# A change to a kernel

A Trainium2 kernel in raw Bass. Each change is traced through the code before it is run; then its result is given, and at the end why.

## The inputs

From the reference program:

~~~python
kernel_name = 'mk_gps_d2_gnn_r16_65ac3d'
~~~

The reference program's inputs, by name, type and shape:

~~~text
x: float32 [1250, 768]
src: int32 [21250]
dst: int32 [21250]
L0_gnn_W1: float32 [768, 768]
L0_gnn_a_src1: float32 [4, 192]
L0_gnn_a_dst1: float32 [4, 192]
L0_gnn_b1: float32 [768]
L0_gnn_W2: float32 [768, 768]
L0_gnn_a_src2: float32 [4, 192]
L0_gnn_a_dst2: float32 [4, 192]
L0_gnn_b2: float32 [768]
L0_mix_qkv_w: float32 [2304, 768]
L0_mix_qkv_b: float32 [2304]
L0_mix_proj_w: float32 [768, 768]
L0_mix_proj_b: float32 [768]
L0_mix_rf: float32 [256, 96]
L0_ffn_router_w: float32 [4, 768]
L0_ffn_router_b: float32 [4]
L0_ffn_w1: float32 [4, 768, 1536]
L0_ffn_b1: float32 [4, 1536]
L0_ffn_w2: float32 [4, 1536, 768]
L0_ffn_b2: float32 [4, 768]
L0_ffn_ln_g: float32 [768]
L0_ffn_ln_b: float32 [768]
L1_gnn_W1: float32 [768, 768]
L1_gnn_att_src1: float32 [768]
L1_gnn_att_dst1: float32 [768]
L1_gnn_b1: float32 [768]
L1_gnn_W2: float32 [768, 768]
L1_gnn_att_src2: float32 [768]
L1_gnn_att_dst2: float32 [768]
L1_gnn_b2: float32 [768]
L1_mix_Wq: float32 [768, 768]
L1_mix_bq: float32 [768]
L1_mix_Wk: float32 [768, 768]
L1_mix_bk: float32 [768]
L1_mix_Wv: float32 [768, 768]
L1_mix_bv: float32 [768]
L1_mix_Wo: float32 [768, 768]
L1_mix_bo: float32 [768]
L1_ffn_router_w: float32 [8, 768]
L1_ffn_w1: float32 [8, 128, 768]
L1_ffn_w2: float32 [8, 768, 128]
~~~

## The kernel

This version passes the check below. Parts that the changes do not touch are left out, as marked.

~~~python
import concourse.bass as bass
from concourse import mybir
from contextlib import ExitStack
F32 = mybir.dt.float32
BF16 = mybir.dt.bfloat16
U16 = mybir.dt.uint16
I32 = mybir.dt.int32
U32 = mybir.dt.uint32
ALU = mybir.AluOpType
ACT = mybir.ActivationFunctionType
AX = mybir.AxisListType.X
N, D = 1250, 768
T, NT = 125, 10
# ... lines 14 to 30 left out
H0, C0 = 4, 192
# ... lines 32 to 39 left out
def front(layer):
    if layer > 1:
        seq = [("h", (t, 0)) for t in range(NT)] + [("asrow", 0)]
        for t in range(NT):
            seq.append(("h", (t, 1)))
            seq += {3: [("rows", 0), ("step", 0)], 7: [("step", 1)]}.get(t, [])
        return seq
    if layer == 0:
# ... lines 48 to 65 stand in the diff
    def turned(stage, groups=range(3)):
        A.extend(("tr", stage, g, k) for g in groups for k in range(KD))
    def gat(layer):
        heads = H0 if layer < 2 else 1
        def rows(h):
            A.extend(("p", layer, h, i, q) for i in range(2) for q in range(3))
        for what, i in front(layer):
            if what == "h":
                A.append(("h", layer) + i)
            elif what in ("s", "turned_s"):
                A.append((what, i))
            elif what == "asrow":
                A.extend(("asrow", layer, i, q) for q in range(3))
            elif what == "rows":
                rows(i)
        if heads > 1:
            A.append(("pt", layer))
            V.extend(("acc", layer, h, b) for h in range(heads) for b in range(5))
        elif layer == 2:
            for g in range(5):
                V.extend((("acc", 2, g, 0), ("sum", g), ("acc", 2, g, 1), ("acc", 2, g, 2)))
        else:
            V.extend(("acc", layer, g, i) for g in range(5) for i in range(4))
    turned("ln0", range(5))
    keys = [("key", i) for i in range(NKEY)]
    def some_keys(n):
        for _ in range(n):
            V.append(keys.pop(0))
    for half in range(2):
        for t in range(NT):
            V.append(("v", t, half))
            some_keys(KEYS_BESIDE[half * NT + t])
    def qk(b):
        for i, x in enumerate("kq"):
            for c in range(3):
                V.append((x, b, c))
# ... lines 102 to 104 left out
    for h in range(MH):
        A.extend(("pk", h, i) for i in range(5))
        A.extend(("pq", h, m, c) for m in range(2) for c in range(3))
        V.append(("kv", h))
        if h in BLOCK_AFTER:
            qk(BLOCK_AFTER[h])
        V.extend(("num", h, i) for i in range(2))
# ... lines 112 to 128 stand in the diff
    for g in range(3):
        for k in range(KD):
            (A, V)[k % 2].append(("tr", "lnf", g, k))
    V.append(("logits",))
    for u in range(11):
        if u < 10:
            A.extend(("f1", u, i) for i in range(6))
        if u > 0:
            V.extend(("f2", u - 1, i) for i in range(4))
    turned("ln1", (0,))
    A.extend(("q1", m, 0) for m in range(KD))
    turned("ln1", (1, 2))
    A.extend(("q1", m, c) for c in (1, 2) for m in range(KD))
    V.extend(("k1", p, i) for p in range(5) for i in "bca")
    V.extend(("v1", t, half) for t in range(2) for half in range(2))
    V.extend(("v1", p, i) for p in range(1, 5) for i in "bca")
    V.extend(("kv1", i) for i in range(2))
    V.extend(("n1", t, i) for t in range(NT) for i in range(2))
    turned("mix1")
    V.extend(("proj1", t, half) for t in range(NT) for half in range(2))
# ... lines 149 to 151 left out
    A.extend(("g1", 0, i) for i in range(4))
    turned("lng", (2,))
    V.extend(("router", c) for c in range(3))
    V.append(("router_turned",))
    A.extend(("g1", 1, i) for i in range(4))
    V.append(("imp",))
    for c in range(6):
        if 1 < c < 5:
            A.extend(("g1", c, i) for i in range(4))
        if c == 0:
            V.append(("gates_turned",))
            V.extend(("gb", 0, i) for i in range(4))
        if c > 0:
            V.extend(("g2", c - 1, i) for i in (range(4) if c == 1 else "bca"))
    return V, A
def gps_kernel(nc, w, out):
    V_LIST, A_LIST = plan()
    V_AT = {name: i for i, name in enumerate(V_LIST)}
    A_AT = {name: i for i, name in enumerate(A_LIST)}
# ... lines 171 to 176 stand in the diff
    XMID0, X1, X2, XMID1, X3 = range(5)
    ctx = ExitStack()
    with ctx:
        def sem(name):
            return ctx.enter_context(nc.semaphore(name))
        ARENA = 53200
        arena = ctx.enter_context(nc.sbuf_tensor("arena", [128, ARENA], F32))
# ... lines 184 to 186 left out
        def mem(at, *shape):
            n = 1
            for s in shape:
                n *= s
            assert at + n <= ARENA, (at, shape)
            v = arena[:, at:at + n]
            if len(shape) == 1:
                return v
            names = "abcd"[:len(shape)]
            return v.rearrange(f"p ({' '.join(names)}) -> p {' '.join(names)}",
                               **{k: s for k, s in zip(names[1:], shape[1:])})
        XT_AT, B_AT, C_AT, D_AT = 0, 7500, 15260, 22940
        W_AT = D_AT + 6250
        F_AT = W_AT + KD * (D + 8)
        ROW_AT = ARENA - 6 * D
        K_AT = ROW_AT - 952
        XT = mem(XT_AT, KD, N)
# ... lines 204 to 209 left out
        ROW = [mem(ROW_AT + i * D, D) for i in range(6)]
        used = [K_AT]
        def small(*shape):
# ... lines 213 to 217 left out
            assert used[0] <= ROW_AT
            return mem(at, *shape) if shape else None
        IDENT = small(128)
# ... lines 221 to 227 left out
        ASC, ADC = SC2[:, 0], SC2[:, 1]
# ... lines 229 to 243 left out
        GATE = small(2)
        CO = small(16)
        IS = small(2, 4)
        B1C = small(2, HM)
        RW0 = small(KD, 4)
        RZ2 = small(2, 3, 2)
        BC = [small(KD) for _ in range(2)]
# ... lines 251 to 256 stand in the diff
        AT = mem(B_AT, KD, N)
        QK_AT = F_AT
        QKW = [mem(QK_AT + i * 1536, 2, KD, 128) for i in range(2)]
        QT, KT, SQ1, SQ2 = (mem(QK_AT + 3072 + i * N, N) for i in range(4))
        SQ3 = ROW[1][:, 0:500]
        PQ = mem(QK_AT + 8072, 2, N)
# ... lines 263 to 285 left out
        CS = [mem(F_AT + 4608, N), mem(F_AT + 4608 + N, N), mem(C_AT + 6250, N)]
        COUNTS = [arena[:, at:at + N].bitcast(U16).rearrange("p (a b) -> p a b", a=2)
                  for at in (F_AT + 7108, ROW_AT + N, ROW_AT + 2 * N)]
        SLOT_M = [mem(F_AT + 8358 + i * D, D) for i in range(2)]
        ZERO = in_d(N)
        QT3, KT3 = ZERO, in_d(N)
# ... lines 292 to 295 left out
        ET4 = [mem(F_AT + i * N, N) for i in range(4)]
        ET1 = [mem(F_AT + i * 2500, NT, 250) for i in range(2)]
        E2_AT = F_AT + 5000
        E24 = [mem(E2_AT + i * N, N) for i in range(2)]
        E21 = mem(E2_AT, NT, 250)
        SUMS = [arena[:, ROW_AT + (2 + i) * D:ROW_AT + (3 + i) * D].bitcast(BF16)[:, 0:N] for i in range(2)]
        PROW_0 = [[mem(F_AT + 7500, N), mem(B_AT + 6360, N)], [mem(B_AT + 3860 + i * N, N) for i in range(2)]]
        SCT = mem(F_AT, N)
        PROW_1 = [[mem(F_AT + 7500 + (2 * s + i) * N, N) for i in range(2)] for s in range(2)]
        PROWS = [PROW_0, PROW_1, PROW_1, PROW_1]
        ASROW_0 = [mem(C_AT + 6250, N), mem(ROW_AT, N)]
        ASROW_1 = [mem(F_AT + 12500, N), mem(F_AT + 3750, N)]
        ASROWS = [ASROW_0, ASROW_1, ASROW_1, ASROW_1]
        TURNED = [mem(C_AT + 6250, 2, 250), mem(C_AT + 6750, 2, 250), mem(F_AT + 11536, 2, 250)]
        WSUM = [ROW[3][:, i * 250:(i + 1) * 250] for i in range(2)]
# ... lines 311 to 331 left out
        QT1 = mem(D_AT, KD, N)
# ... lines 333 to 339 left out
        XS = [mem(D_AT + KD * N + i * 1500, 4, 3, T) for i in range(2)]
        assert D_AT + KD * N + 3000 <= F_AT
# ... lines 342 to 365 left out
        LGT = mem(B_AT, N)
        GATE_ROWS = mem(B_AT + N, T)
        GATE_B = [mem(at, 2, E1, T) for at in (B_AT + 1400, B_AT + 3400, B_AT + 5400, C_AT)]
        v_filled, a_filled = sem("v_filled"), sem("a_filled")
        v_drained, a_drained = sem("v_drained"), sem("a_drained")
# ... lines 371 to 385 left out
        mask_saved = sem("mask_saved")
        max_done = sem("maxima_made")
        b1_loaded, lt8_made = sem("b1_loaded"), sem("lt8_made")
        neg_loaded, ct_loaded = [sem(f"neg_loaded{i}") for i in range(5)], sem("ct_loaded")
        norm_row_made = sem("norm_row_made")
        wa_made, wa_kept = sem("score_weights_made"), sem("score_weights_kept")
        gw_loaded = [sem(f"gat_weight_loaded{i}") for i in range(4)]
# ... lines 393 to 398 stand in the diff
        et_made, et_used = sem("weights_made"), sem("weights_used")
        et_summed, xt_made = sem("weights_summed"), sem("next_input_made")
        y_loaded = [sem(f"tiles_loaded{i}") for i in range(5)]
        y_stored = [sem(f"tiles_stored{i}") for i in range(5)]
        pooled, routed, gate_exp = sem("pooled"), sem("experts_chosen"), sem("gate_exp")
        idx_made = sem("expert_index_made")
        rw_loaded = sem("router_loaded")
# ... lines 406 to 427 left out
        def _(pe):
            count = {"V": 0, "A": 0}
            def fill(ring, name):
                at, banks, drained = (V_AT, BANKS_V, v_drained) if ring == "V" else (A_AT, BANKS_A, a_drained)
                i = at[name]
                assert i == count[ring], (name, i, count[ring])
                count[ring] += 1
                if i >= len(banks):
                    pe.wait_ge(drained, i - len(banks) + 1)
                return banks[i % len(banks)]
            def ring_of(stage, k):
                return "V" if stage == "lnf" and k % 2 else "A"
            def mm(o, lhsT, rhs, start, stop, share=False):
                return pe.matmul(o, lhsT, rhs, start=start, stop=stop, skip_group_check=share)
            def turn(stage, source, ready, groups=range(3), table=TG):
                for g in groups:
                    t0, n = table[g]
                    for k in range(KD):
                        ready(t0 + n - 1)
                        ring = ring_of(stage, k)
                        b = fill(ring, ("tr", stage, g, k))
                        for i in range(n):
                            last = pe.transpose(b[:, i * T:(i + 1) * T], source[0:T, t0 + i, k * 128:(k + 1) * 128],
                                                IDENT[0:T, 0:T])
                        last.then_inc(v_filled if ring == "V" else a_filled, 1)
            def turned(stage, g=2):
                pe.wait_ge(a_drained, A_AT[("tr", stage, g, KD - 1)] + 1)
            def natural_product(ring, name, weight, n, xt, blocks=KD, n0=0, tile=0):
                b = fill(ring, name)
# ... lines 457 to 459 left out
                last.then_inc(v_filled if ring == "V" else a_filled, 1)
# ... lines 461 to 467 left out
            def key_rows():
                i = keys.pop(0)
                pe.wait_ge(keys_made, 1)
                b = fill("V", ("key", i))
                for j in range(min(KEYG, EC - i * KEYG)):
                    c = i * KEYG + j
                    last = pe.transpose(b[0:T, j * T:(j + 1) * T], KEY[0:T, c:c + 1].to_broadcast([T, T]),
                                        IDENT[0:T, 0:T])
# ... lines 476 to 485 left out
            def qk(blk):
                pe.wait_ge(qkw_loaded[blk % 2], 48 * (blk // 2 + 1))
                for i, x in ((1, "k"), (0, "q")):
                    for c, (n0, n) in enumerate(CH):
                        b = fill("V", (x, blk, c))
# ... lines 491 to 499 left out
            for h in range(MH):
# ... lines 501 to 503 left out
                for i in range(5):
                    b = fill("A", ("pk", h, i))
# ... lines 506 to 508 left out
                    last.then_inc(a_filled, 1)
                pe.wait_ge(folded, 6 * blk + 6)
                for m in range(2):
                    for c, (n0, n) in enumerate(CH):
                        b = fill("A", ("pq", h, m, c))
                        mm(b[:, 0:n], RFT[:, m * 128:(m + 1) * 128], qt[:, n0:n0 + n],
                           True, True).then_inc(a_filled, 1)
                pe.wait_ge(a_drained, A_AT[("pk", h, 4)] + 1)
                pe.wait_ge(v_ones, 1)
                pe.wait_ge(v_drained, V_AT[("v", NT - 1, 1)] + 1)
                b = fill("V", ("kv", h))
# ... lines 520 to 526 left out
                pe.wait_ge(a_drained, A_AT[("pq", h, 1, 2)] + 1)
                pe.wait_ge(v_drained, V_AT[("kv", h)] + 1)
                for i in range(2):
                    b = fill("V", ("num", h, i))
# ... lines 531 to 541 left out
            def mask(j):
                pe.wait_ge(count_summed, j + 1)
                for g, (t0, n) in enumerate(TG):
                    b = fill("V", ("mask", j, g))
                    for i in range(n):
                        last = pe.transpose(b[0:T, i * T:(i + 1) * T], CS[j % 3][0:T, (t0 + i) * T:(t0 + i + 1) * T],
                                            IDENT[0:T, 0:T])
                    last.then_inc(v_filled, 1)
            def column_rows(name, col):
                for q, (t0, n) in enumerate(TG):
                    b = fill("A", name + (q,))
                    for i in range(n):
                        last = pe.transpose(b[:, i * T:(i + 1) * T], col[0:T, t0 + i:t0 + i + 1].to_broadcast([T, 128]),
                                            IDENT[0:T, 0:T])
                    last.then_inc(a_filled, 1)
            pe.wait_ge(wa_made, 1)
            pe.wait_ge(h_ones, 1)
# ... lines 559 to 574 stand in the diff
                scores = 2 * heads
                beside = scores if layer != 1 else 0
                pe.wait_ge(wa_made, layer + 1)
                pe.wait_ge(h_ones, (2, 3, 4, 4)[layer])
                for what, i in front(layer):
                    if what == "asrow":
                        pe.wait_ge(as_made, layer + 1)
                        column_rows(("asrow", layer, i), ASC[:, i, :])
                    elif what == "h":
# ... lines 584 to 586 left out
                        natural_product("A", ("h", layer) + i, weight, HALF + beside * (1 - half), XT,
                                        n0=half * HALF + (scores if half else scores - beside), tile=t)
                    elif what == "s":
                        n0, n = CH[i]
                        b = fill("A", ("s", i))
                        for k in range(KD):
                            last = mm(b[0:2 * H0, 0:n], WS8[:, k, 0:2 * H0], XT[:, k, n0:n0 + n], k == 0, k == KD - 1)
                        last.then_inc(a_filled, 1)
                    elif what == "turned_s":
                        pe.wait_ge(a_drained, A_AT[("s", 2)] + 1)
                        b = fill("A", ("turned_s", 0))
                        for t in range(NT):
                            last = pe.transpose(b[0:T, t * 2 * H0:(t + 1) * 2 * H0], SCT[0:2 * H0, t * T:(t + 1) * T],
                                                IDENT[0:2 * H0, 0:2 * H0])
                        last.then_inc(a_filled, 1)
                    elif what == "rows":
                        rows(layer, i)
            def turned_columns(layer):
                pe.wait_ge(p_made, (layer + 1) * H0)
                b = fill("A", ("pt", layer))
                n = (H0 - 1) * NT
                for i, col in enumerate((P1C, P2C)):
                    last = pe.transpose(b[0:n, i * T:(i + 1) * T], col[0:T, 1:H0, :].rearrange("p a b -> p (a b)"),
                                        IDENT[0:T, 0:T])
                last.then_inc(a_filled, 1)
            def gat4(layer):
                gat_front(layer)
                turned_columns(layer)
                pe.wait_ge(a_drained, A_AT[("h", layer, NT - 1, 1)] + 1)
                for h in range(H0):
                    banks = [None] * 5
                    for j in range(NT):
                        n = (layer * H0 + h) * NT + j
                        pe.wait_ge(et_made, n + 1)
                        for t in range(NT):
                            if j == 0 and t % 2 == 0:
                                banks[t // 2] = fill("V", ("acc", layer, h, t // 2))
# ... lines 624 to 630 left out
            def rows(layer, h, parts=range(2)):
                pe.wait_ge(p_made, (0, H0, 2 * H0, 2 * H0 + 1)[layer] + h + 1)
                for i in parts:
                    column_rows(("p", layer, h, i), (P1C, P2C)[i][:, h, :])
            def gat1_turned():
                gat_front(2)
                pe.wait_ge(a_drained, A_AT[("h", 2, NT - 1, 1)] + 1)
                for g in range(5):
                    pe.wait_ge(et_made, 80 + g + 1)
                    for i in range(3):
                        b = fill("V", ("acc", 2, g, i))
# ... lines 642 to 647 left out
                        if i == 0:
                            pe.wait_ge(et_summed, g + 1)
                            b = fill("V", ("sum", g))
                            mm(b[:, 0:250], ONES[0:T, 0:1].to_broadcast([T, 128]), WSUM[g % 2][0:T],
                               True, True).then_inc(v_filled, 1)
            def gat1(layer):
                gat_front(layer)
                pe.wait_ge(a_drained, A_AT[("h", layer, NT - 1, 1)] + 1)
                for g in range(5):
                    pe.wait_ge(et_made, 80 + (layer - 2) * 5 + g + 1)
                    for tt in range(2):
                        for p in range(2):
                            b = fill("V", ("acc", layer, g, 2 * tt + p))
# ... lines 661 to 673 left out
            mm(b[:, 0:4], ONES[:, 0:1].to_broadcast([128, 128]), POOLC[:, 0:4], True, True).then_inc(v_filled, 1)
            for u in range(11):
                if u < 10:
                    e, c = divmod(u, 5)
                    for i in range(6):
# ... lines 679 to 688 left out
                        last.then_inc(a_filled, 1)
# ... lines 690 to 700 left out
            def q1(c):
                n0, n = CH[c]
                for m in range(KD):
# ... lines 704 to 706 left out
                    last.then_inc(a_filled, 1)
# ... lines 708 to 777 left out
            def up1(c, parts=range(4)):
                pe.wait_ge(gw1_loaded, 16)
                for i in parts:
# ... lines 781 to 786 left out
                    last.then_inc(a_filled, 1)
# ... lines 788 to 838 left out
            for c in range(6):
                if 1 < c < 5:
                    up1(c)
                if c == 0:
                    pe.wait_ge(gates_made, 1)
                    b = fill("V", ("gates_turned",))
                    pe.transpose(b[0:NT * E1, 0:T], GG[0:T].rearrange("p a b -> p (a b)"),
                                 IDENT[0:T, 0:T]).then_inc(v_filled, 1)
# ... lines 847 to 854 left out
                if c > 0:
# ... lines 856 to 863 left out
                    for i in range(4):
                        tt, half = divmod(i, 2)
                        b = fill("V", ("g2", c - 1, i))
# ... lines 867 to 870 left out
            assert count == {"V": len(V_LIST), "A": len(A_LIST)}
        @block.scalar
        def _(act):
            count = [0]
            own = [0]
            def bank(name):
                i = A_AT[name]
                assert i == count[0], (name, i, count[0])
                count[0] += 1
                return BANKS_A[i % ABANKS]
            def turn(stage, into, bias=None, groups=range(3), table=TG):
                for g in groups:
                    t0, n = table[g]
                    for k in range(KD):
                        act.wait_ge(a_filled, A_AT[("tr", stage, g, k)] + 1)
                        b = bank(("tr", stage, g, k))
                        o, i = into[:, k, t0 * T:(t0 + n) * T], b[:, 0:n * T]
                        if bias is None:
                            act.activation(o, i, ACT.Copy).then_inc(a_drained, 1)
                        else:
                            act.activation(o, i, ACT.Relu, bias=bias[:, k:k + 1]).then_inc(a_drained, 1)
# ... lines 892 to 928 left out
            for h in range(MH):
                for i in range(5):
                    act.wait_ge(a_filled, A_AT[("pk", h, i)] + 1)
                    b = bank(("pk", h, i))
                    act.activation(PK[0:T, 2 * i:2 * i + 2, :].rearrange("p a b -> p (a b)"), b[0:T, 0:2 * RF],
                                   ACT.Exp).then_inc(a_drained, 1)
                for m in range(2):
                    for c, (n0, n) in enumerate(CH):
                        act.wait_ge(a_filled, A_AT[("pq", h, m, c)] + 1)
                        b = bank(("pq", h, m, c))
                        act.activation(PQ[:, m, n0:n0 + n], b[:, 0:n], ACT.Exp).then_inc(a_drained, 1)
# ... lines 940 to 942 left out
            def rows(layer, h, parts=range(2)):
                for i in parts:
                    for q, (t0, n) in enumerate(TG):
                        act.wait_ge(a_filled, A_AT[("p", layer, h, i, q)] + 1)
                        b = bank(("p", layer, h, i, q))
                        act.activation(PROWS[layer][h % 2][i][:, t0 * T:(t0 + n) * T], b[:, 0:n * T],
                                       ACT.Copy).then_inc(a_drained, 1)
# ... lines 950 to 955 stand in the diff
                    act.wait_ge(prow_loaded[h % 2], 32 * (2 * layer + (h + 1) // 2) if h % 2 else 32 * (layer + 1))
                m = n - 4
                if m >= 0:
                    ml, mh, mj = m // (H0 * NT), m // NT % H0, m % NT
                    if mj < NT - 1:
                        act.wait_ge(et_used, (ml * H0 + mh) * (NT - 1) + mj + 1)
                    else:
                        act.wait_ge(v_filled, V_AT[("acc", ml, mh, 4)] + 1)
                act.activation(ET4[n % 4][0:T, :], PROWS[layer][h % 2][0][0:T, :], ACT.Exp, bias=ASC[0:T, h, j:j + 1])
# ... lines 965 to 973 left out
            def step1(layer, i):
                n = 80 + (layer - 2) * 5 + i
                act.wait_ge(a_drained, A_AT[("p", layer, 0, 1, 2)] + 1)
# ... lines 977 to 979 left out
                for j in range(NT):
                    act.activation(ET1[i % 2][0:T, j, :], PROW_1[0][0][0:T, cols], ACT.Exp, bias=ASC[0:T, 0, j:j + 1])
# ... lines 982 to 987 left out
            def h_tile(layer, t, half):
                act.wait_ge(a_filled, A_AT[("h", layer, t, half)] + 1)
                b = bank(("h", layer, t, half))
                if layer < 2:
                    o = hn_pair(layer, t, half)
                    v = b[0:T, 0:HALF]
                    if layer == 0 and half == 0:
                        act.activation(SC2[0:T, :, :, t], b[0:T, 0:2 * H0].rearrange("p (a h) -> p a h", a=2), ACT.Copy)
                        v = b[0:T, 2 * H0:HALF + 2 * H0]
                    v = v.rearrange("p (a b) -> p a b", a=2)
                else:
                    o = HN1[0:T, t, half * HALF:(half + 1) * HALF]
                    v = b[0:T, 0:HALF]
                    if half == 0:
                        act.activation(SC2[0:T, :, 0, t], b[0:T, 0:2], ACT.Copy)
# ... lines 1003 to 1010 stand in the diff
                    act.activation(ASROWS[layer][h % 2][:, t0 * T:(t0 + n) * T], b[:, 0:n * T],
                                   ACT.Copy).then_inc(a_drained, 1)
# ... lines 1013 to 1020 stand in the diff
                if layer in (0, 2):
                    for k in range(2):
                        act.wait_ge(slot_stored[k], (160, 0, 480)[layer])
                done = 0
                for what, i in front(layer):
                    if what == "h":
                        h_tile(layer, *i)
                    elif what == "s":
                        n0, n = CH[i]
                        act.wait_ge(a_filled, A_AT[("s", i)] + 1)
                        act.activation(SCT[0:2 * H0, n0:n0 + n], bank(("s", i))[0:2 * H0, 0:n], ACT.Copy).then_inc(a_drained, 1)
                    elif what == "turned_s":
                        act.wait_ge(a_filled, A_AT[("turned_s", 0)] + 1)
                        act.activation(SC2[0:T], bank(("turned_s", 0))[0:T, 0:2 * H0 * NT].rearrange(
                            "p (t a h) -> p a h t", t=NT, a=2), ACT.Copy).then_inc(a_drained, 1)
                    elif what == "asrow":
                        asrow(layer, i)
                    elif what == "rows":
                        rows(layer, i)
# ... lines 1040 to 1042 left out
                if layer < 2:
                    act.wait_ge(a_filled, A_AT[("pt", layer)] + 1)
                    b = bank(("pt", layer))
                    act.activation(PT[0:(H0 - 1) * NT].rearrange("p a b -> p (a b)"), b[0:(H0 - 1) * NT, 0:2 * T],
                                   ACT.Copy).then_inc(a_drained, 1)
# ... lines 1048 to 1059 left out
            def turn_lnf(g):
                t0, n = TG[g]
                for k in range(0, KD, 2):
                    act.wait_ge(a_filled, A_AT[("tr", "lnf", g, k)] + 1)
                    b = bank(("tr", "lnf", g, k))
                    act.activation(XT[:, k, t0 * T:(t0 + n) * T], b[:, 0:n * T], ACT.Copy,
                                   accum_out=POOL3[:, k, g:g + 1]).then_inc(a_drained, 1)
# ... lines 1067 to 1079 left out
            for u in range(10):
# ... lines 1081 to 1086 left out
                for i in range(6):
                    act.wait_ge(a_filled, A_AT[("f1", u, i)] + 1)
# ... lines 1089 to 1093 left out
                    last.then_inc(a_drained, 1)
# ... lines 1095 to 1110 left out
            act.activation(NBQ1, BQ1, ACT.Copy, scale=-1.0).then_inc(act_step, 1)
# ... lines 1112 to 1114 left out
            for c, (n0, n) in enumerate(CH):
                if c == 1:
                    turn("ln1", XT, groups=(1, 2))
                for m in range(KD):
                    if (c, m) == (0, 2):
                        pair_deviation(9)
                    act.wait_ge(a_filled, A_AT[("q1", m, c)] + 1)
# ... lines 1122 to 1127 left out
                    act.activation(TR[n_te % 2][:, 0:n], b[:, 0:n], ACT.Relu, bias=BQ1[:, m:m + 1]).then_inc(a_drained, 1)
# ... lines 1129 to 1155 left out
            def up1(c):
                for i in range(4):
                    act.wait_ge(a_filled, A_AT[("g1", c, i)] + 1)
                    b = bank(("g1", c, i))
                    act.activation(GA[c % 2][:, 2 * i:2 * i + 2, :], b[:, 0:500].rearrange("p (a b) -> p a b", a=2),
                                           ACT.Silu).then_inc(a_drained, 1)
# ... lines 1162 to 1169 left out
        def _(dve):
            count = [0]
            own = [0]
            def bank(name):
                i = V_AT[name]
                assert i == count[0], (name, i, count[0])
                count[0] += 1
                return BANKS_V[i % VBANKS]
# ... lines 1178 to 1237 left out
            dve.scalar_tensor_tensor(KEY[0:T], SRCF[0:T], float(N), DSTF[0:T], ALU.mult, ALU.add).then_inc(keys_made, 1)
# ... lines 1239 to 1242 left out
            def key_group():
# ... lines 1244 to 1246 left out
                for j in range(min(KEYG, EC - i * KEYG)):
                    c = i * KEYG + j
                    row = b[0:T, j * T:(j + 1) * T]
# ... lines 1250 to 1305 left out
            def score_weights(layer, blocks):
                heads = H0 if layer < 2 else 1
                a_s, a_d = (ROW[4], ROW[0], ROW[2], ROW[3], ROW[0], ROW[4], ROW[1], ROW[2])[2 * layer:2 * layer + 2]
# ... lines 1309 to 1314 left out
                for k in blocks:
                    for h in range(heads):
                        for i, row in enumerate((a_s, a_d)):
                            cols = slice(h * width, (h + 1) * width)
                            after(tok[i])
                            ins = dve.tensor_tensor_reduce(WA_PART[layer][i], weight[:, k, cols], row[:, cols], 1.0, 0.0,
# ... lines 1321 to 1327 left out
            now(dve.tensor_tensor(ROW[5][0:T], ROW[1][0:T], ROW[5][0:T], ALU.add))
# ... lines 1329 to 1331 left out
            for h in range(MH):
# ... lines 1333 to 1337 left out
                for i in range(2):
# ... lines 1339 to 1344 left out
                    dve.tensor_tensor(Y[0:T, 5 * i:5 * i + 5, h * MD:(h + 1) * MD], v[:, :, 0:MD],
                                              r.unsqueeze(2).to_broadcast([T, 5, MD]), ALU.mult).then_inc(v_drained, 1)
# ... lines 1347 to 1350 left out
                elif 3 < h < 7:
# ... lines 1352 to 1370 left out
            def count_sum(j):
# ... lines 1372 to 1375 left out
                dve.tensor_tensor(own_block, own_block, IDENT[0:T, 0:T], ALU.add).then_inc(count_summed, 1)
            def mask(t, half):
# ... lines 1378 to 1382 left out
                for g, (t0, n) in enumerate(TG):
                    dve.wait_ge(v_filled, V_AT[("mask", j, g)] + 1)
                    b = bank(("mask", j, g))
                    dve.tensor_scalar(NEG[0:T, t0:t0 + n, j * T:(j + 1) * T],
                                              b[0:T, 0:n * T].rearrange("p (a b) -> p a b", a=n),
                                              0.0, NEG_BIG, ALU.is_equal, ALU.mult).then_inc(v_drained, 1)
                if j + 1 < NT:
                    count_sum(j + 1)
            heads_done, maxima_done = [0], [0]
# ... lines 1392 to 1398 stand in the diff
                after(tok[n % 2])
                ins = dve.tensor_tensor_reduce(SUMS[n % 2][0:T] if layer < 2 else E24[n % 2][0:T, :], NEG[0:T, t, :],
                                               ASROWS[layer][h % 2][0:T, :], 1.0, -3e38, ALU.add, ALU.max, MX[0:T, h, t:t + 1])
                if t < NT - 1:
                    tok[n % 2] = step(ins)
                    return
                ins.then_inc(max_done, 1)
                heads_done[0] += 1
                dve.wait_ge(max_done, heads_done[0])
# ... lines 1408 to 1413 left out
            def source_scores(layer):
                hs = slice(0, H0 if layer < 2 else 1)
                dve.wait_ge(a_drained, A_AT[("turned_s", 0) if layer == 1 else ("h", layer, NT - 1, 0)] + 1)
                dve.tensor_scalar(AS2[0:T, hs], ASC[0:T, hs], SLOPE, None, ALU.mult).then_inc(as_made, 1)
# ... lines 1418 to 1425 left out
            for t in range(NT):
                project("proj", t, SLOT_M, ROW[5], mask)
                for _ in range(MAXIMA_AFTER.get(t, 0)):
                    maximum(0, *maxima.pop(0))
            assert not maxima
            def gat4(layer):
# ... lines 1432 to 1434 left out
                def drain_head(h):
                    for k in range(5):
# ... lines 1437 to 1442 left out
                        if layer == 0:
                            dve.tensor_tensor(Y[0:T, 2 * k:2 * k + 2, cols], v[:, :, 0:C0],
                                              r.unsqueeze(2).to_broadcast([T, 2, C0]), ALU.mult).then_inc(v_drained, 1)
# ... lines 1446 to 1489 left out
            def gat1(layer):
# ... lines 1491 to 1515 left out
                def drain_turned(g):
# ... lines 1517 to 1523 left out
                    for i in range(3):
                        dve.wait_ge(v_filled, V_AT[("acc", 2, g, i)] + 1)
                        b = b0 if i == 0 else bank(("acc", 2, g, i))
                        dve.tensor_tensor(TURNED[i], b[:, 0:500].rearrange("p (a b) -> p a b", a=2),
                                          WRCP.unsqueeze(1).to_broadcast([128, 2, 250]), ALU.mult).then_inc(v_drained, 1)
# ... lines 1529 to 1562 left out
            dve.wait_ge(a_drained, A_AT[("tr", "lnf", 2, KD - 2)] + 1)
# ... lines 1564 to 1568 left out
            dve.scalar_tensor_tensor(LG[:, :], b[:, 0:4], 1.0 / N, RB[:, :], ALU.mult, ALU.add).then_inc(v_drained, 1)
# ... lines 1570 to 1602 left out
            def clamp(u, i):
                dve.wait_ge(a_drained, A_AT[("f1", u, i)] + 1)
# ... lines 1605 to 1767 left out
            for c, (n0, n) in enumerate(CH):
# ... lines 1769 to 1773 left out
                if c == 1:
                    dve.wait_ge(m1w[1], 16)
                    dve.wait_ge(a_drained, A_AT[("tr", "ln1", 2, KD - 1)] + 1)
# ... lines 1777 to 1908 left out
            for c in range(6):
                if c == 0:
# ... lines 1911 to 1915 left out
                    for i in range(4):
                        dve.wait_ge(a_drained, A_AT[("g1", 0, i)] + 1)
# ... lines 1918 to 1921 left out
                elif c < 5:
                    dve.wait_ge(gate_rows_loaded[c - 1], 16)
                    for i in range(4):
                        dve.wait_ge(a_drained, A_AT[("g1", c, i)] + 1)
# ... lines 1926 to 2005 left out
        def _(sp):
            def load(o, i, s):
                sp.dma_start(o, i).then_inc(s, 16)
# ... lines 2009 to 2013 left out
            def vf(name):
                sp.wait_ge(v_filled, V_AT[name] + 1)
            def af(name):
                sp.wait_ge(a_filled, A_AT[name] + 1)
# ... lines 2018 to 2027 left out
            sp.wait_ge(zeros_made, 1)
# ... lines 2029 to 2031 left out
            load(RFT[0:MD], w["mix0_rf"], m0_small)
            load(QKB[0:MD], w["mix0_qkb"], m0_small)
            for r in range(3):
                load(QKB3[MD:128, r], w["mix0_qkb"][32 * r:32 * r + 32], m0_small)
            row_load(1, "mix0_bp", m0_small)
            def block_load(blk):
                g, r = divmod(blk, 3)
                for i in range(2):
                    load(QKW[blk % 2][:, i, :, 0:MD], w["mix0_qk"][4 * g + r][:, i], qkw_loaded[blk % 2])
                    if blk > 1:
                        sp.wait_ge(qkw_loaded[blk % 2], 48 * (blk // 2) + 16 * (i + 1))
                load(QKW[blk % 2][:, :, :, MD:128], w["mix0_qk"][4 * g + 3][:, :, :, 32 * r:32 * r + 32], qkw_loaded[blk % 2])
            def pieces_load(o, i, s):
                for k in range(KD):
                    for half in range(2):
                        n = slice(half * HALF, (half + 1) * HALF)
                        load(o[:, k, n], i[:, k, n], s)
                        sp.wait_ge(s, 16 * (2 * k + half + 1))
            block_load(0)
            block_load(1)
            load(RW0, w["ffn0_rw"], rw_loaded)
            load(RB, w["ffn0_rb"].to_broadcast([128, 4]), rw_loaded)
# ... lines 2054 to 2056 left out
            load(BC[0], w["gat0_bc"], bc_loaded)
# ... lines 2058 to 2060 left out
            sp.wait_ge(v_drained, V_AT[("v", NT - 1, 1)] + 1)
# ... lines 2062 to 2065 left out
            sp.wait_ge(wa_kept, 1)
# ... lines 2067 to 2076 left out
            def residual(n_pass, src, slots, dst, beside=lambda t: None, reused=lambda t: None,
                         behind=lambda t: None, begun=False):
                def get(t):
                    residual_get(n_pass, src, slots, t)
                if not begun:
                    get(0)
                    get(1)
                beside(0)
                beside(1)
                for t in range(NT):
                    n = n_pass * NT + t
                    sp.wait_ge(slot_done, n + 1)
                    o = dst[t * T:(t + 1) * T, :]
                    tile_load(o, slots[n % 2], slot_stored[n % 2])
                    stores[n % 2] += 32
                    behind(t)
                    if t + 2 < NT:
                        sp.wait_ge(slot_stored[n % 2], stores[n % 2])
                        reused(t)
                        get(t + 2)
                        beside(t + 2)
                for k in range(2):
                    sp.wait_ge(slot_stored[k], stores[k])
# ... lines 2100 to 2107 left out
            for t in range(2):
                residual_get(0, x, SLOT_M, t)
            for k in range(2):
                sp.wait_ge(added[k], 16 * (EC // 2))
            def count_load(j):
                if j >= 3:
                    sp.wait_ge(count_summed, j - 2)
                for k in range(2):
                    tile_load(COUNTS[j % 3][:, k, :], counts[k][j * T * N:(j + 1) * T * N, :].rearrange("(p n) o -> p (n o)", p=T),
# ... lines 2117 to 2126 stand in the diff
            sp.wait_ge(mask_saved, 64)
            af(("h", 0, NT - 1, 1))
            load(WS8[:, :, 2 * H0:], w["gat1_w"], gw_loaded[1])
            def target_rows(layer, between=lambda: None):
                sp.wait_ge(a_drained, A_AT[("pt", layer)] + 1)
                for i in range(2):
                    load(prow_dram[layer][i], PT[0:(H0 - 1) * NT, i, :], prow_saved)
                sp.wait_ge(prow_saved, 32 * (layer + 1))
                for h in range(1, H0):
                    if h == 2:
                        between()
                    if h > 1:
                        sp.wait_ge(slopes_made, (layer * H0 + h - 1) * NT)
                    for i in range(2):
                        row = prow_dram[layer][i, (h - 1) * NT:h * NT, :].rearrange("t q -> (t q)").rearrange("(o n) -> o n", o=1)
                        load(PROWS[layer][h % 2][i][0:T], row.to_broadcast([T, N]), prow_loaded[h % 2])
            def mask_load(stage, pieces=range(5)):
                for i in pieces:
                    if i % 2 == 0:
                        af(("tr", stage, i // 2, KD - 1))
                    tile_load(NEG[:, 2 * i:2 * i + 2, :].rearrange("p a b -> p (a b)"), neg_dram[:, 2 * i * N:(2 * i + 2) * N],
                              neg_loaded[i])
            target_rows(0)
            mask_load("gat0")
# ... lines 2151 to 2156 stand in the diff
                sp.wait_ge(v_drained, V_AT[("acc", 1, H0 - 1, i)] + 1)
                tiles_store(res[X1], i)
            sp.wait_ge(idx_made, 1)
            chosen = [sp.value_load(IDXI[0:1, 0:1], min_val=0, max_val=3)]
            for i, n0, n in ((0, 0, 128), (6, 128, 128), (1, 256, 256), (2, 512, 256), (3, 768, 256), (4, 1024, 256), (5, 1280, 256)):
                m = slice(n0, n0 + n)
                load(W1[:, :, m], w["ffn0_w1"][bass.DynSlice(chosen[0], 1)].rearrange(
                    "e p (k n) -> (e p) k n", k=KD)[:, :, m], f1_first[i])
                if i == 6:
                    chosen.append(sp.value_load(IDXI[0:1, 1:2], min_val=0, max_val=3))
                    for s in range(2):
                        load(B1C[:, s, :], w["ffn0_b1"][bass.DynSlice(chosen[s], 1)].rearrange("e p n -> (e p) n"), b1_loaded)
            for s in range(2):
                load(ROW[2 + s], w["ffn0_b2"][bass.DynSlice(chosen[s], 1), :].to_broadcast([128, D]), frow_loaded)
            for i in range(5):
                sp.wait_ge(y_stored[i], 32)
            load(W2.rearrange("p a b -> p (a b)"), w["ffn0_w2"][bass.DynSlice(chosen[0], 1)].rearrange("e p n -> (e p) n"), f2_loaded[0])
            af(("f1", 4, 5))
            load(W1.rearrange("p a b -> p (a b)"), w["ffn0_w1"][bass.DynSlice(chosen[1], 1)].rearrange("e p n -> (e p) n"), f1_loaded[1])
            vf(("f2", 4, 3))
            load(W2.rearrange("p a b -> p (a b)"), w["ffn0_w2"][bass.DynSlice(chosen[1], 1)].rearrange("e p n -> (e p) n"), f2_loaded[1])
# ... lines 2178 to 2180 left out
            def mixer_load(t):
                if t == 7:
                    sp.wait_ge(act_made, 10)
                    load(WQ, w["mix1_wq"], m1w[0])
                if t == 9:
                    vf(("f2", 9, 3))
                    load(WF[1], w["mix1_wk"], m1w[1])
                    load(BQ1, w["mix1_bq"], m1_small)
                    load(WF[0], w["mix1_wv"], m1w[2])
            residual(1, res[X1], SLOT_F, res[X2], mixer_load, lambda t: sp.wait_ge(pair_normed, t + 1))
            row_load(5, "gat3_b", grow_loaded[3])
            for t in range(2):
                residual_get(2, res[X2], SLOT_1, t)
            vf(("v1", 4, "a"))
            load(WF[1], w["mix1_wo"], m1w[3])
            vf(("n1", NT - 1, 1))
            tile_load(CT.rearrange("p a b -> p (a b)"), ct_dram, ct_loaded)
            load(WS[:, :, 2:], w["gat2_w"], gw_loaded[2])
            row_load(0, "gat2_as", grow_loaded[2])
            row_load(4, "gat2_ad", grow_loaded[2])
            load(BC[1], w["gat2_bc"], grow_loaded[2])
            residual(2, res[X2], SLOT_1, res[XMID1],
                     lambda t: mask_load("mix1", {0: (0, 1), 7: (2, 3), 9: (4,)}.get(t, ())), begun=True)
# ... lines 2204 to 2206 left out
            load(WS[:, :, 2:], w["gat3_w"], gw_loaded[3])
            sp.wait_ge(max_done, 2 * H0 + 2)
            tiles_load(res[XMID1])
            for i in range(5):
                if i == 3:
                    sp.wait_ge(et_made, 90)
                    load(GW1, w["ffn1_w1"], gw1_loaded)
                    load(RWT, w["ffn1_rw"], grw_loaded)
                sp.wait_ge(v_drained, V_AT[("acc", 3, i, 3)] + 1)
                tiles_store(res[X3], i)
            load(GW2, w["ffn1_w2"], gw2_loaded)
            for i in range(5):
                sp.wait_ge(y_stored[i], 64)
            def gate_rows(t):
                if t == 1:
                    sp.wait_ge(gate_rows_made, 1)
                    load(gates_dram, GATE_ROWS[0:NT * E1], gate_rows_saved)
                    sp.wait_ge(gate_rows_saved, 16)
                    for c in range(1, 5):
                        rows = gates_dram[2 * c * E1:2 * (c + 1) * E1, :].rearrange("a b -> (a b)").rearrange(
                            "(o n) -> o n", o=1)
                        load(GATE_B[c - 1].rearrange("p a b c -> p (a b c)"), rows.to_broadcast([128, 2 * E1 * T]),
                             gate_rows_loaded[c - 1])
            residual(3, res[X3], SLOT_2, out, gate_rows)
def _inputs(inputs):
# ... lines 2232 to 2236 left out
    def row(v):
# ... lines 2238 to 2260 left out
    for i, (layer, n) in enumerate(((0, 1), (0, 2), (1, 1), (1, 2))):
# ... lines 2262 to 2281 left out
~~~

## The check

Each version is built for the chip and then run in the instruction-level simulator with its race detector on. The run must end, and the outputs must be finite and agree with the reference within bounds. A version can fail by a data race, a semaphore race, a deadlock, NaN or inf, wrong values, a read of memory that it has not written, or a refusal by the build. The simulator fills memory that was never written with NaN and refuses most reads of bytes that still belong to an earlier tile. The race detector takes semaphore waits and drains, with what follows from them, as order. Queue order serves between TensorE's matmuls and transposes, except in the row-tile case below; on another engine it does not order a compute instruction's write after an earlier compute instruction's read, whatever the distance. It also counts as data races, when nothing orders them, two engines on one PSUM bank and 32-partition quadrant, reads included; two matmuls from different row tiles of one tiling mode into one bank and quadrant; and two Pool instructions in which different Q7 cores both read or both write the same 16 partitions, the cores being counted from each operand's start partition. A wait on an engine's compute instruction covers its earlier compute instructions. Most reads of SBUF or PSUM bytes last written under another tensor's name are refused, padding included.

## Change 1, to the kernel above

~~~diff
--- before.py
+++ after.py
@@ -48,18 +48,17 @@
         seq = []
         for t in range(NT):
             seq.append(("h", (t, 1)))
-            seq += {3: [("asrow", 3)], 4: [("rows", 0)], 5: [("step", 0)], 8: [("step", 1)]}.get(t, [])
+            seq += {4: [("rows", 0)], 5: [("step", 0)], 8: [("step", 1)]}.get(t, [])
         return seq
     seq = [("s", c) for c in range(3)]
     for t in range(NT):
         seq.append(("h", (t, 0)))
-        seq += {0: [("turned_s", 0)], 1: [("asrow", 0), ("asrow", 1)], 8: [("asrow", 2)]}.get(t, [])
+        seq += {0: [("turned_s", 0)]}.get(t, [])
     for t in range(NT):
         seq.append(("h", (t, 1)))
-        seq += {2: [("asrow", 3)], 4: [("rows", 0)], 5: [("step", 0)], 8: [("step", 1)]}.get(t, [])
+        seq += {4: [("rows", 0)], 5: [("step", 0)], 8: [("step", 1)]}.get(t, [])
     return seq
 COUNTS_BESIDE = {0: (3,), 1: (4,), 2: (5, 6), 3: (7, 8), 4: (9,)}
-ASROW_AFTER = {4: (0, 1), 8: (2,)}
 MAXIMA_AFTER = {5: 5, 6: 4, 7: 4, 8: 4, 9: 23}
 def plan():
     V, A = [], []
@@ -112,17 +111,14 @@
         some_keys(KEYS_AFTER_HEAD[h])
     assert not keys
     turned("mix0")
-    def asrow(h):
-        A.extend(("asrow", 0, h, q) for q in range(3))
     for t in range(NT):
         A.append(("h", 0, t, 0))
+    A.append(("ast",))
     for t in range(NT):
         for half in range(2):
             if 2 * t + half < NT:
                 V.extend(("mask", 2 * t + half, g) for g in range(3))
             V.append(("proj", t, half))
-        for h in ASROW_AFTER.get(t, ()):
-            asrow(h)
     gat(0)
     turned("gat0")
     gat(1)
@@ -171,6 +167,7 @@
     counts = [nc.dram_tensor(f"count_matrix{i}", [CNT, 1], U16).ap() for i in range(2)]
     ct_dram = nc.dram_tensor("ct_saved", [T, NT * N], U16).ap()
     neg_dram = nc.dram_tensor("neg_saved", [T, NT * N], BF16).ap()
+    as_dram = nc.dram_tensor("source_rows", [2, H0 * NT, T], F32).ap()
     prow_dram = [nc.dram_tensor(f"target_rows{i}", [2, (H0 - 1) * NT, T], F32).ap() for i in range(2)]
     gates_dram = nc.dram_tensor("gate_rows", [NT * E1, T], F32).ap()
     res = [nc.dram_tensor(f"residual{i}", [N, D], F32).ap() for i in range(5)]
@@ -251,6 +248,7 @@
         POOL3 = small(KD, 3)
         POOLW = small(KD, 3, 4)
         WA1S = small(KD, 2 * H0)
+        AST = mem(ROW_AT + 1000, T)
         PT = ROW[2][:, 0:2 * T].rearrange("p (a b) -> p a b", a=2)
         STATS4 = ROW[5][:, 0:NT * H0 * 6].rearrange("p (a b c) -> p a b c", a=NT, b=H0)
         V0 = mem(B_AT, NT, MH, MD + 1)
@@ -393,6 +391,7 @@
         grow_loaded = [sem(f"gat_rows_loaded{i}") for i in range(4)]
         as_made, p_made, h_ones = sem("source_scores_made"), sem("target_scores_made"), sem("h_ones_made")
         gatb_loaded, bc_loaded = sem("gat1_bias_loaded"), sem("gat0_bias_loaded")
+        as_saved, asrow_loaded = sem("source_rows_saved"), [sem(f"source_rows_loaded{i}") for i in range(2)]
         prow_saved, prow_turned = sem("target_rows_saved"), sem("target_rows_turned")
         prow_loaded = [sem(f"target_rows_loaded{i}") for i in range(2)]
         slopes_made, larger_made = sem("slopes_made"), sem("larger_made")
@@ -559,16 +558,14 @@
             for t in range(NT):
                 natural_product("A", ("h", 0, t, 0), WS8, HALF + 2 * H0, XT, tile=t)
             pe.wait_ge(a_drained, A_AT[("h", 0, NT - 1, 0)] + 1)
+            b = fill("A", ("ast",))
+            pe.transpose(b[0:H0 * NT, 0:T], ASC[0:T].rearrange("p a b -> p (a b)"), IDENT[0:T, 0:T]).then_inc(a_filled, 1)
             pe.wait_ge(wp_loaded, 192)
             for t in range(NT):
                 for half in range(2):
                     if 2 * t + half < NT:
                         mask(2 * t + half)
                     natural_product("V", ("proj", t, half), WP, HALF, AT, n0=half * HALF, tile=t)
-                if t == 4:
-                    pe.wait_ge(v_drained, V_AT[("mask", NT - 1, 2)] + 1)
-                for h in ASROW_AFTER.get(t, ()):
-                    column_rows(("asrow", 0, h), ASC[:, h, :])
             def gat_front(layer):
                 heads = H0 if layer < 2 else 1
                 weight = (WS8, WS8, WS, WS)[layer]
@@ -950,6 +947,8 @@
             def step4(layer, i):
                 h, j = divmod(i, NT)
                 n = layer * H0 * NT + i
+                if (layer, i) == (1, 0):
+                    act.wait_ge(as_saved, 32)
                 if h == 0:
                     act.wait_ge(a_drained, A_AT[("p", layer, 0, 1, 2)] + 1)
                 elif j == 0:
@@ -1003,8 +1002,6 @@
                         v = b[0:T, 2:HALF + 2]
                 act.activation(o, v, ACT.Copy).then_inc(a_drained, 1)
             def asrow(layer, h):
-                if h > 1:
-                    act.wait_ge(max_done, layer * H0 + h - 1)
                 for q, (t0, n) in enumerate(TG):
                     act.wait_ge(a_filled, A_AT[("asrow", layer, h, q)] + 1)
                     b = bank(("asrow", layer, h, q))
@@ -1013,8 +1010,8 @@
             act.wait_ge(h_ones, 1)
             for t in range(NT):
                 h_tile(0, t, 0)
-            for h in range(H0 - 1):
-                asrow(0, h)
+            act.wait_ge(a_filled, A_AT[("ast",)] + 1)
+            act.activation(AST[0:H0 * NT], bank(("ast",))[0:H0 * NT, 0:T], ACT.Copy).then_inc(a_drained, 1)
             def gat(layer):
                 step = step4 if layer < 2 else step1
                 act.wait_ge(h_ones, (2, 3, 4, 4)[layer])
@@ -1392,7 +1389,9 @@
             def maximum(layer, h, t):
                 n = maxima_done[0]
                 maxima_done[0] += 1
-                if t == 0:
+                if t == 0 and layer < 2:
+                    dve.wait_ge(asrow_loaded[h % 2], 16 * (2 * layer + h // 2 + 1))
+                elif t == 0:
                     dve.wait_ge(a_drained, A_AT[("asrow", layer, h, 2)] + 1)
                 if 0 < layer < 3 and h == 0 and t % 2 == 0:
                     dve.wait_ge(neg_loaded[t // 2], 32 * layer)
@@ -2117,10 +2116,26 @@
                               count_loaded[j % 3])
             for j in range(3):
                 count_load(j)
-            def later_counts(t):
+            def source_row(layer, h):
+                if h > 1:
+                    sp.wait_ge(max_done, layer * H0 + h - 1)
+                row = as_dram[layer, h * NT:(h + 1) * NT, :].rearrange("t q -> (t q)").rearrange("(o n) -> o n", o=1)
+                load(ASROWS[layer][h % 2][0:T], row.to_broadcast([T, N]), asrow_loaded[h % 2])
+            def beside_projection(t):
                 for j in COUNTS_BESIDE.get(t, ()):
                     count_load(j)
-            residual(0, x, SLOT_M, res[XMID0], later_counts, begun=True)
+                if t == 0:
+                    sp.wait_ge(a_drained, A_AT[("ast",)] + 1)
+                    load(as_dram[0], AST[0:H0 * NT], as_saved)
+                if t == 6:
+                    sp.wait_ge(as_saved, 16)
+                    sp.wait_ge(v_drained, V_AT[("mask", NT - 1, 2)] + 1)
+                    source_row(0, 0)
+                    source_row(0, 1)
+                if t == 9:
+                    source_row(0, 2)
+            residual(0, x, SLOT_M, res[XMID0], beside_projection, begun=True)
+            source_row(0, 3)
             sp.wait_ge(v_drained, V_AT[("mask", NT - 1, 2)] + 1)
             tile_load(ct_dram, CT.rearrange("p a b -> p (a b)"), mask_saved)
             tile_load(neg_dram, NEG.rearrange("p a b -> p (a b)"), mask_saved)
@@ -2151,6 +2166,11 @@
             row_load(4, "ffn0_g", frow_loaded)
             sp.wait_ge(wa_made, 2)
             row_load(0, "ffn0_b", frow_loaded)
+            sp.wait_ge(a_drained, A_AT[("s", 2)] + 1)
+            load(as_dram[1].rearrange("(a t) q -> a (t q)", a=H0), SCT[0:H0], as_saved)
+            sp.wait_ge(as_saved, 32)
+            for h in range(H0):
+                source_row(1, h)
             sp.wait_ge(max_done, 2 * H0)
             target_rows(1, lambda: tiles_load(res[XMID0]))
             for i in range(5):
~~~

### Trace

1. Hunks in order.
- `front`: drops `asrow` for layers 0 and 1. `ASROW_AFTER` goes.
- `plan`: one `("ast",)` after the ten `("h", 0, t, 0)`.
- DRAM `as_dram [2, 40, 125]`.
- `AST = mem(ROW_AT + 1000, T)`.
- Semaphores `as_saved`, `asrow_loaded[2]`.
- PE: one transpose of `ASC`; the column_rows and the mask wait removed.
- ACT: `step4` waits `as_saved` 32 at (1,0); `max_done` wait in `asrow` removed; AST copy added.
- DVE: `maximum` waits `asrow_loaded` for layers below 2.
- SP: `source_row`, `beside_projection`, `source_row(0, 3)`, and a layer 1 block that saves `SCT[0:H0]`.

2. Ring order. The A list has h(0,0..9,0), then ast, then `gat(0)`. PE fills h ten times, waits on h(0,9,0), fills ast, then goes to projections (V ring). ACT runs `h_tile(0, t, 0)` for ten, then takes `bank(("ast",))`. All three agree. In layers 2 and 3 `asrow` stays in `front`, plan, PE and ACT, always with h = 0, so the dropped `if h > 1` line never applied there.

3. Transpose shapes. `ASC[0:T].rearrange("p a b -> p (a b)")` is [125, 40]: row order h*10+t. Output `b[0:40, 0:125]` is 500 bytes, inside one bank. SC2 was written by ACT and PE waited `a_drained` on h(0,9,0), which covers the earlier tiles. AST[0:40] goes to `as_dram[0]` [40,125]. `source_row` flattens rows h*10..h*10+9 to 1250 values at t*125+q, the node order that column_rows gave. It writes partitions 0..124, and `maximum` reads `[0:T]`. Values agree.

4. Does AST sit on live data? AST is ROW_AT+1000..1125, inside ROW[1] (768..1536), inside SQ3 (768..1268) and inside ASROW_0[1] (0..1250). COUNTS[1] starts at ROW_AT+1250, beyond it. The printed DVE read of ROW[1] is the `ROW[5]` sum, before the head loop; SQ3 belongs to the heads. `pe.wait_ge(wa_made, 1)` and the mix0 chain stand before the h products. The exact place of `wa_made` is left out, but the mix0 chain follows the heads, so that row is spent by then. No printed line uses it between. The overlap with ASROW_0[1] is closed by `sp.wait_ge(as_saved, 16)` before `source_row(0, 1)`.

5. Does `source_row(0, 0)` hit a live CS[2]? ASROW_0[0] is C_AT+6250 = CS[2], read by PE in masks 2, 5, 8. SP waits `v_drained` on ("mask", 9, 2). That DVE instruction waited for a PE transpose after all of mask 8's, and it is later on DVE than every printed `count_sum`. Ordered.

6. Deadlock in layer 0. `beside(0)` runs first: count_load(3), then the wait for ast. PE reaches ast before its `wp_loaded` wait and needs nothing from SP past this point. `beside(6)` is called in the loop at t = 4, after `slot_done` 5; mask 9 is 2*4+1, thus in projection 4, and its counts came in `beside(4)`. DVE wants row 0 after projection 5, whose tile was fetched at t = 3. `beside(9)` runs at t = 7, after get(9), and waits `max_done` 1. Maxima done are 5, 9, then 13 after projections 5, 6, 7; if taken head by head, the tenth comes after projection 7, using row 0 only. After projection 9 the remaining 23 need row 2 (issued at t = 7) and row 3, issued after the residual with `max_done` 2, which heads 0 and 1 meet without row 3. No cycle. The list that sets the maxima order is left out; the `t < NT - 1` test and `heads_done` assume this order.

7. Semaphore values. `asrow_loaded[0]`: 16 for (0,0), 32 for (0,2), 48 for (1,0), 64 for (1,2); the wait formula 16*(2*layer + h//2 + 1) gives the same. `[1]`: 16, 32, 48, 64 for h = 1, 3. Each next DMA on a slot follows `max_done` of the head two back, so no two are in flight on one semaphore; layer 1's first follow all of layer 0. The Trainium skill's DMA page warns that two DMAs in flight sharing a semaphore can fill each other's count; here they do not overlap. `as_saved`: the second load follows the wait on 16. No race.

8. Layer 1 save. SCT rows are a*4+h by the `turned_s` pattern "t a h", so rows 0..3 are the source scores. `as_dram[1]` as "(a t) q -> a (t q)" is [4,1250], matching. SP waits `a_drained` on ("s", 2). SCT is F_AT..+1250, equal to ET4[0]; its next writer is step4 with n = 40, 40 % 4 = 0, and that step waits `as_saved` 32. ET4[1] starts at +1250, so no other early write.

9. Does `source_row(1, 1)` collide? ASROW_1[1] is F_AT+3750, which is ET4[3]. The last layer 0 reader is PE's acc for n = 39, earlier in PE than the ("s", c) matmuls that ACT drained, so SP's wait covers it. The next writer other than `source_row` is step 3 of layer 1. `front` issues only steps 0 and 1; PE's `pt` waits `p_made` 8, and ACT waits for its fill. The remaining steps stand in left-out lines near it, where the `done` counter points after `pt`. All four heads' maxima precede `p_made` 8. ASROW_1[0], F_AT+12500..13750, ends at 47596, below K_AT 47640, clear of PROW_1 (up to +12500).

10. Did the removed PE wait on `as_made` order ACT's reads of AS2? In the old layer 0, asrow 3 carried it. Now rows(0) goes through `p_made`. DVE's printed projection loop holds all 40 maxima and no `source_scores`, and head 3 formerly depended on `as_made`, so `source_scores(0)` comes before the loop and ahead of head 0's targets. In layer 1 head 0's maxima formerly needed it too. `step4` waits on the drained p rows, hence still ordered. SC2's overwrite by `turned_s` is behind the same chain.

11. Layer 1 deadlock. SP waits s(2), saves, issues rows 0 and 1, then `max_done` 5 and 6, then 8. From SP, DVE's maxima need only those rows and NEG, whose `mask_load("gat0")` is earlier on SP. ACT's new wait needs only the save. It ends.

12. Other effect: h tiles of half 1 formerly behind ACT's `max_done` wait can run earlier. Tiles 0 to 3 of layer 0 already ran ahead of it. `hn_pair` is left out, so this stays a small risk. DMA operands are plain f32 copies, legal on SP.

13. Weighing: no fault found. The riskiest new access is the broadcast into ASROW_1[1] over ET4[3], with SCT over ET4[0] next; `sp.wait_ge(a_drained, A_AT[("s", 2)] + 1)` and `act.wait_ge(as_saved, 32)` close them. The forecast is a pass, with remaining doubt on left-out buffers.

Verdict before the run: it passes the check (chance of passing: 83 in 100).

### Result

The version passed the check. It also gave the right result on a Trainium2 chip.

## Why change 1 passed

A near version failed with a data race:

~~~text
RaceCondition: Single-core race (core 0)
WRITE(arena) without proper synchronization with prior op WRITE(arena) that updates counts_loaded1 to 16, but this WRITE only waited on counts_loaded1 >= 0. The prior op is SDMA packets on HWDGE queue of SP (qSPDynamicHW) engines 0,1,2,3,4,5,6,7,8,9,10,11,12,13,14,15 (#93 on engine 0).
Prior Instruction I-14972 :  SP DMACopy out=[dt.uint16@arena_set+99684:[[106400, 112], [1, 1250]]] in=[dt.uint16@count_matrix0_set+156250:[[1250, 112], [1, 1250]]] queue=qSPDynamicHW mode=Copy oob_is_err=True cce_op=AluOpType.bypass single_packet=False ant_dge_precooked=True  update:S[counts_loaded1]+=16
[cut]
~~~

From that version to this one:

~~~diff
--- before.py
+++ after.py
@@ -249,5 +249,5 @@
         POOLW = small(KD, 3, 4)
         WA1S = small(KD, 2 * H0)
-        AST = ROW[2][:, 2 * T:3 * T]
+        AST = mem(ROW_AT + 1000, T)
         PT = ROW[2][:, 0:2 * T].rearrange("p (a b) -> p a b", a=2)
         STATS4 = ROW[5][:, 0:NT * H0 * 6].rearrange("p (a b c) -> p a b c", a=NT, b=H0)
~~~

The fragile place is the address of `AST`. ACT writes it in `act.activation(AST[0:H0 * NT], ...)` after waiting only for `a_filled` of `("ast",)`; no printed line makes that write wait for a count load. SP issues `count_load(j)` for j = 0, 1, 2 before the residual, so `COUNTS[1]` may be filling at the time.

ROW_AT is 53200 - 4608 = 48592. The message's destination, uint16 element 99684, is float word 49842, or ROW_AT + 1250: the first half of `COUNTS[1]`. Its source offset 156250 is T * N, so j = 1. The near version's `ROW[2][:, 2 * T:3 * T]` is ROW_AT + 1786 to 1911, inside that buffer (1250 to 2500). The shown part of the message does not name the second writer, but the two versions differ only in the address of `AST`, and the ACT copy is the only write to `AST`.

`AST = mem(ROW_AT + 1000, T)` covers 1000 to 1125 and ends below 1250. It now lies in `ASROW_0[1]` (ROW_AT + 0 to 1250), but SP runs `sp.wait_ge(as_saved, 16)` before `source_row(0, 1)`, so that broadcast follows the save. The rule, from the check and the message, is that a semaphore wait or a drain must order writes to the same bytes by an engine and a DMA.

The trace in hindsight. The forecast was right. Step 4 decided it: `AST` at ROW_AT + 1000 to 1125, `COUNTS[1]` starting at ROW_AT + 1250, and `as_saved` before the overlapping row load. Step 13 ranked `ASROW_1[1]` over `ET4[3]` as the riskiest access, whereas the near run broke at `AST`. One sentence of step 12 is false as it stands: the old ACT code ran `asrow(0, 2)`, with its wait for `max_done` 1, before every half-1 tile of layer 0, so tiles 0 to 3 ran ahead only of the wait for `max_done` 2 in `asrow(0, 3)`. Step 4 (order of `wa_made` and the last use of ROW[1]), step 6 (maxima order), step 9 (later layer 1 steps), step 10 (`p_made` chain) and step 12 (`hn_pair`) rested on left-out lines; the passing simulator run settles those doubts for the checker, and the right chip result shows no harm in that run.

To carry over. When a change places a small staging buffer in a shared arena, work out its word range against every buffer that a DMA may be filling at that time, and for each overlap find the semaphore wait that orders the two writes.
